# A change to a kernel

A Trainium2 kernel in Tile for eight cores. Each change is traced through the code before it is run; then its result is given, and at the end why.

## The inputs

From the reference program:

~~~python
kernel_name = 'mk_metaformer_d1_conv_nhwc256_r2_0e5ce5'
~~~

The reference program's inputs, by name, type and shape, before any split over the cores:

~~~text
x: bfloat16 [1, 192, 192, 128]
L0_conv_l_pair: bfloat16 [1, 192, 192, 128]
L0_conv_protein_pair: bfloat16 [1, 192, 192, 128]
L0_conv_inter_pair: bfloat16 [1, 192, 192, 128]
L0_conv_z_mask: bfloat16 [1, 192, 192]
L0_conv_ln_g: bfloat16 [128]
L0_conv_ln_b: bfloat16 [128]
L0_conv_lnc_g: bfloat16 [64]
L0_conv_lnc_b: bfloat16 [64]
L0_conv_Wg1: bfloat16 [128, 64]
L0_conv_bg1: bfloat16 [64]
L0_conv_Wg2: bfloat16 [128, 64]
L0_conv_bg2: bfloat16 [64]
L0_conv_Wg3: bfloat16 [128, 64]
L0_conv_bg3: bfloat16 [64]
L0_conv_W1: bfloat16 [128, 64]
L0_conv_b1: bfloat16 [64]
L0_conv_W2: bfloat16 [128, 64]
L0_conv_b2: bfloat16 [64]
L0_conv_W3: bfloat16 [128, 64]
L0_conv_b3: bfloat16 [64]
L0_conv_Wend: bfloat16 [128, 128]
L0_conv_bend: bfloat16 [128]
L0_conv_Wsum: bfloat16 [64, 128]
L0_conv_bsum: bfloat16 [128]
L0_ffn_Wr: bfloat16 [128, 8]
L0_ffn_br: bfloat16 [8]
L0_ffn_W1: bfloat16 [8, 128, 256]
L0_ffn_b1: bfloat16 [8, 256]
L0_ffn_W2: bfloat16 [8, 256, 128]
L0_ffn_b2: bfloat16 [8, 128]
L0_ffn_gamma: bfloat16 [128]
L0_ffn_beta: bfloat16 [128]
~~~

## The kernel

This version passes the check below. Parts that the changes do not touch are left out, as marked.

~~~python
import concourse.bass as bass
import concourse.tile as tile
from concourse import mybir
from concourse.libnrt import PhysicalAddress, logical_to_physical_core_id
from concourse.kernels.custom_comms.operand import get_peer_info
from concourse.masks import make_identity
A = mybir.ActivationFunctionType
ALU = mybir.AluOpType
AX = mybir.AxisListType
BF = mybir.dt.bfloat16
F32 = mybir.dt.float32
I32 = mybir.dt.int32
RG = [list(range(8))]
MAGIC = float(0x5F3759DF)
NTOK = 192 * 192
CAP = 5760.0
def input_shard_spec():
    s = ("core_a", "core_b", "hbm")
    return {
        "x": (None, s, None, None),
        "L0_conv_inter_pair": (None, s, None, None),
        "L0_conv_z_mask": (None, s, None),
        "L0_conv_l_pair": (None, None, s, None),
        "L0_conv_protein_pair": (None, None, s, None),
    }
def kernel(tc, ins, outs):
    nc = tc.nc
    V, S, P, T, SP = nc.vector, nc.scalar, nc.gpsimd, nc.tensor, nc.sync
    out = outs[0]
    pieces = [[(0, 0, 2)], [(0, 2, 6)], [(1, 0, 4)], [(1, 4, 6), (2, 0, 2)], [(2, 2, 6)], [(3, 0, 4)],
              [(3, 4, 6), (4, 0, 2)], [(4, 2, 6)], [(5, 0, 4)], [(5, 4, 6)]]
# ... lines 32 to 34 left out
    ):
        mm_cm = tc.psum_pool(name="mm", bufs=3)
        mmp = mm_cm.__enter__()
        wk = tc.sbuf_pool(name="work", bufs=2)
        wk_cm, wk = wk, wk.__enter__()
        sm_cm = tc.psum_pool(name="small", bufs=1)
        smp = sm_cm.__enter__()
        bank = smp.tile([128, 512], F32, name="bank")
        bank_bc = bank[:, 0:384].bitcast(BF)
        bank_st = bank[:, 384:456].rearrange("p (a s) -> p a s", s=2)
        def mm(n=128, name="mm"):
            return mmp.tile([128, 2, 512], F32, name=name, tag="mm")
        ones = cst.tile([128, 128], BF, name="ones")
# ... lines 48 to 51 left out
        ident = cst.tile([128, 128], BF, name="ident")
# ... lines 53 to 57 left out
        def load_row(v, u, nm):
            t = big.tile([128, 2, 6, 128], BF, name=nm, offset=[32768, 96832, 99904][u])
            SP.dma_start(
                out=t[:], in_=v[1536 * u:1536 * u + 1536, :].rearrange("(h p a) c -> p h a c", h=2, p=128)
            )
            return t
        def load_col(v, u, nm, perm):
            t = wk.tile([96, 2, 8, 128], BF, name=nm, tag="nat", bufs=4)
            if perm:
                for hi in range(2):
                    SP.dma_start(out=t[:, hi], in_=v[:, 8 * u:8 * u + 8, :].rearrange(
                        "(a h b) k c -> h a b k c", h=2, b=4)[hi])
                return t
            SP.dma_start(out=t[:], in_=v[:, 8 * u:8 * u + 8, :].rearrange("(i p) k c -> p i k c", p=96))
            return t
        ET = mybir.EngineType
        x_nat = []
        for u in range(3):
            t = wk.tile([128, 2, 6, 128], BF, name=f"x_nat{u}", tag="nat", bufs=4)
# ... lines 77 to 81 left out
        wraw = big.tile([128, 512], BF, name="wraw", offset=53760)
        w_order = ["Wg1", "W1", "Wg2", "W2", "Wg3", "W3", "Wend"]
        def load_w(n, eng):
            w = ins["L0_conv_" + n]
            pos = 64 * w_order.index(n)
            eng.dma_start(out=wraw[:, pos:pos + w.shape[1]], in_=w[:, :])
        for n in w_order[4:]:
            load_w(n, S)
        bt = cst.tile([8, 128], BF, name="bt")
        gt = cst.tile([4, 128], BF, name="gt")
# ... lines 92 to 102 left out
        inv = cst.tile([128, 1], BF, name="inv")
        V.memset(inv[:], 1.0 / 128)
        ind2 = cst.tile([128, 2], BF, name="ind2")
# ... lines 106 to 108 left out
        warm = cst.tile([128, 8], F32, name="warm")
        S.activation(warm[:, 0:1], inv[:], A.Sigmoid)
        cmat = cst.tile([128, 128], BF, name="cmat")
        V.tensor_scalar(cmat[:], ident[:], 1.0 / 128, None, ALU.subtract)
        cmat64 = cst.tile([64, 64], BF, name="cmat64")
        V.tensor_scalar(cmat64[:], ident[0:64, 0:64], 1.0 / 64, None, ALU.subtract)
        def tr_tile(name, big_slot=False):
            if big_slot:
                return mm(name=name)[:, 0, :].bitcast(BF)
            return smp.tile([128, 1024], BF, name=name, tag="tr", bufs=1)[:]
        lncol = cst.tile([128, 4], F32, name="lncol")
        lnb = cst.tile([128, 2], BF, name="lnb")
        wscl = big.tile([128, 512], BF, name="wscl", offset=54784)
        wc = cst.tile([128, 512], BF, name="wc")
        colb = cst.tile([128, 8], F32, name="colb")
        wss = cst.tile([64, 128], BF, name="wss")
        wsc = cst.tile([128, 128], BF, name="wsc")
        wsraw = cst.tile([64, 128], BF, name="wsraw")
        m_hc = big.tile([128, 3, 768], BF, name="m_hc", offset=49152)
        def load_masks():
            SP.dma_start(out=wsraw[:], in_=ins["L0_conv_Wsum"][:, :])
            for h in range(2):
                SP.dma_start(
                    out=m_hc[64 * h:64 * h + 64],
                    in_=ins["L0_conv_z_mask"][:, :, :].rearrange(
                        "b (u h k) s -> h b u (k s)", u=3, h=2)[h].to_broadcast([64, 3, 768]))
        def prep_a():
            pc = mm(name="pc")[:, 0, :]
            T.matmul(pc[:, 0:4], gt[:], ident[0:4, 0:4], start=True, stop=True)
            V.tensor_copy(lncol[:, 0:2], pc[:, 0:2])
            V.tensor_copy(lncol[0:64, 2:4], pc[0:64, 2:4])
            V.tensor_copy(lnb[:, 0:1], pc[:, 1:2])
            V.tensor_copy(lnb[0:64, 1:2], pc[0:64, 3:4])
            V.tensor_scalar(wscl[:], wraw[:], lncol[:, 0:1], 0.375, ALU.mult, ALU.mult)
            V.tensor_scalar(wss[:], wsraw[:], lncol[0:64, 2:3], None, ALU.mult)
        def prep_b():
            pw = mm(name="pw")
            T.matmul(pw[:, 0, :], cmat[:], wscl[:], start=True, stop=True)
            for h in range(2):
                T.matmul(pw[64 * h:64 * h + 64, 1, 0:128], cmat64[:], wss[:], start=True, stop=True)
            V.tensor_copy(wc[:], pw[:, 0, :])
            V.tensor_copy(wsc[:], pw[:, 1, 0:128])
        def prep_c():
            pm = mm(name="pb")
            pb = pm[:, 0, :]
            T.matmul(pb[:, 0:8], bt[:], ident[0:8, 0:8], start=True, stop=False)
            for j in range(6):
                for h in range(2):
                    T.matmul(pb[64 * h:64 * h + 64, j:j + 1], wraw[:, 64 * j:64 * j + 64], lnb[:, 0:1],
                             start=False, stop=False)
            T.matmul(pb[:, 6:7], wraw[:, 384:512], lnb[:, 0:1], start=False, stop=False)
            T.matmul(pb[:, 7:8], wsraw[:], lnb[0:64, 1:2], start=False, stop=True)
            V.tensor_copy(colb[:], pb[:, 0:8])
        def newton_steps(m, e2, n, dst, eps, gain=1.0):
            m2 = wk.tile([128, 64], F32, name="nwm2", tag="nwm2", bufs=2)[:, :n]
            v = wk.tile([128, 64], F32, name="nwv", tag="nwv", bufs=3)[:, :n]
            y = wk.tile([128, 64], F32, name="nwy", tag="nwy", bufs=2)[:, :n]
            t = wk.tile([128, 64], F32, name="nwt", tag="nwt", bufs=2)[:, :n]
            w = wk.tile([128, 64], F32, name="nww", tag="nww", bufs=2)[:, :n]
            return [
                lambda: S.activation(m2, m, A.Square),
                lambda: V.scalar_tensor_tensor(v, e2, eps, m2, ALU.add, ALU.subtract),
            ] + rsqrt_steps(v, y, t, w, dst, gain)
        def rsqrt_steps(v, y, t, w, dst, gain=1.0):
            steps = [
                lambda: V.tensor_scalar(y.bitcast(I32), v.bitcast(I32), -0.5, MAGIC, ALU.mult, ALU.add),
                lambda: V.scalar_tensor_tensor(t, y, 1.0, y, ALU.mult, ALU.mult),
                lambda: V.tensor_tensor(t, t, v, ALU.mult),
                lambda: V.scalar_tensor_tensor(w, t, -10.0 / 3, t, ALU.add, ALU.mult),
            ]
            if gain == 1.0:
                return steps + [lambda: V.scalar_tensor_tensor(dst, w, 5.0, y, ALU.add, ALU.mult)]
            return steps + [lambda: V.tensor_scalar(w, w, 5.0, gain, ALU.add, ALU.mult),
                            lambda: V.tensor_tensor(dst, w, y, ALU.mult)]
        def rstd_act(m, e2, n, dst, eps):
            m2 = wk.tile([128, 64], F32, name="nwm2", tag="nwm2", bufs=2)[:, :n]
            v = wk.tile([128, 64], F32, name="nwv", tag="nwv", bufs=3)[:, :n]
            S.activation(m2, m, A.Square)
            V.scalar_tensor_tensor(v, e2, eps, m2, ALU.add, ALU.subtract)
            S.activation(m2, v, A.Sqrt)
            with nc.allow_low_precision(reason="the factor is used in bf16"):
                V.reciprocal(dst, m2)
        GX = (1.0 + 1e-5) ** -0.5
        EX = 1e-11 / (1.0 + 1e-5)
        def bcast(rs, h, name, spare=False):
            bc = tr_tile(name)[:, 0:768] if spare else bank_bc
            for a in range(6):
                T.transpose(bc[:, 128 * a:128 * a + 128], rs[:, h, a:a + 1].to_broadcast([128, 128]), ident[:])
            return bc
        queue = []
        values = []
        def main_op():
            if queue:
                queue.pop(0)()
        def gate(xs, gi, vi, dst, at=False):
            G = mm(name="G")
# ... lines 205 to 209 left out
            sg = wk.tile([128, 2, 384], BF, name="sg", tag="sg", bufs=3)
            S.activation(sg[:], G[:, :, 0:384], A.Sigmoid, bias=colb[:, gi:gi + 1])
            def value():
                W = mm(name="Vv")
# ... lines 214 to 227 left out
        d_ab1 = big.tile([96, 2, 8, 192], BF, name="d_ab1", offset=0)
        d_ab2 = big.tile([96, 2, 8, 192], BF, name="d_ab2", offset=6144)
        d_pp = big.tile([96, 2, 8, 192], BF, name="d_pp", offset=12288)
        d_lp = big.tile([96, 2, 8, 192], BF, name="d_lp", offset=18432)
        recv = big.tile([128, 12, 192], BF, name="recv", offset=73728)
        ssum = big.tile([9, 8], F32, name="ssum", offset=96768)
        shared = [d_ab1, d_ab2, d_pp, d_lp, recv, ssum]
        with tc.collective(replica_groups=RG, shared_outs=[t[:] for t in shared], sems=7) as cc:
            sems = cc.sems
            xraw = big.tile([128, 6, 768], BF, name="xraw", offset=78336)
            xs_x = big.tile([128, 24 * 192], BF, name="xs_x", offset=58368)
            s_ab1 = wk.tile([128, 3, 768], BF, name="s_ab1", tag="s_gate", bufs=2)
            s_ab2 = big.tile([128, 3, 768], BF, name="s_ab2", offset=24576)
            abip = big.tile([128, 3, 768], BF, name="abip", offset=67584)
            gm = big.tile([128, 6, 768], BF, name="gm", offset=87552)
            s_g = {"ab1": s_ab1}
            nats, raws, rss, xss, sts, items, later = {}, {}, {}, {}, {}, [], []
            def load(t, u):
                if t == 0:
                    return x_nat[u]
                return load_col((lpv, ppv)[t - 1], u, f"nat{t}_{u}", t == 2)
            def stage_a(i):
# ... lines 250 to 259 left out
                if t == 3:
                    if h == 0:
                        xss[t, u] = wk.tile([128, 1536], BF, name="xs_i", tag="nat", bufs=4)[:]
# ... lines 263 to 265 left out
                else:
                    raw = xraw[:, 2 * u + h] if t == 0 else wk.tile([128, 768], BF, name="rawc", tag="rawc", bufs=13)[:]
# ... lines 268 to 276 left out
            def warm_tr(tr, n):
                for k in range(n):
                    T.transpose(tr[:, 768 + 128 * (k % 2):896 + 128 * (k % 2)], ident[:], ident[:])
            nops, pops, lazy = [], [], []
            def natural_ops():
                s6 = wk.tile([128, 36, 6], F32, name="ns6", tag="ns6", bufs=1)
                d, w, v, y, t, rs = [wk.tile([128, 36], F32, name=m, tag=m, bufs=1) for m in
                                     ("nsd", "nsw", "nsv", "nsy", "nst", "nsr")]
                def col(c):
                    return nats[3, c // 12][:, c // 6 % 2, c % 6]
# ... lines 287 to 298 left out
            def natural(i):
                for ops, n in ((nops, slot_n.get(i, 0)), (pops, int(i in (16, 17, 18)))):
                    for f in ops[:n]:
                        f()
                    del ops[:n]
            sqs = {}
            def stage_sq(i):
                sqs[i] = wk.tile([128, 768], BF, name="sq", tag="sq", bufs=4)
                if i in (10, 12, 15, 17):
                    S.activation(sqs[i][:], raws[i], A.Square)
                elif i in (7, 9, 11, 13):
                    P.tensor_tensor(sqs[i][:], raws[i], raws[i], ALU.mult)
                else:
                    V.tensor_tensor(sqs[i][:], raws[i], raws[i], ALU.mult)
                for _ in range(4 if i < LAG else 1):
                    main_op()
            def stage_st(i):
# ... lines 316 to 322 left out
                if i % 6 == 5:
                    rss[t] = wk.tile([128, 6, 6], BF, name="rs", tag="rs", bufs=2)
# ... lines 325 to 330 left out
            def stage_b(i, late):
                t, u, h = i // 6, i % 6 // 2, i % 2
                while i % 6 == 0 and queue:
                    main_op()
                if h == 0:
                    xss[t, u] = (xs_x[:, 1536 * u:1536 * u + 1536] if t == 0 else
                                 wk.tile([128, 1536], BF, name="xs", tag="xs_c", bufs=2)[:])
                bc = bcast(rss[t], 2 * u + h, "bc", late and h == 1)
                V.tensor_tensor(xss[t, u][:, 768 * h:768 * h + 768], raws[i], bc, ALU.mult)
                main_op()
                if h == 1:
                    items.extend(stage_c(t, u))
            def send_units(dst, src, u, sem):
                n = 0
                for h in range(2):
                    n += cc.remote_dma_broadcast_einops(
                        dst[32 * u:32 * u + 32, h],
                        src[64 * h:64 * h + 64, u].rearrange("c (k n) -> c k n", k=4),
                        remote_sem=sem, rearrange="R (S c) k n -> S (R k) c n")
                return n
            tot = {1: 0, 2: 0, 0: 0}
            def g_ab1(u):
                ab1 = wk.tile([128, 768], BF, name="ab1", tag="ab1", bufs=2)
                gate(xss[0, u], 0, 1, ab1[:])
                def mask():
                    P.tensor_tensor(s_ab1[:, u], ab1[:], m_hc[:, u], ALU.mult)
                    tot[0] += send_units(d_ab1, s_ab1, u, sems[0])
                    if u == 2:
                        cc.wait_inc(sems[0], tot[0], acquire=[d_ab1[:]])
                later.append(mask)
            def g_ab2(u):
                ab2 = wk.tile([128, 768], BF, name="ab2", tag="ab1", bufs=2)
                gate(xss[0, u], 2, 3, ab2[:])
                def mask():
                    P.tensor_tensor(s_ab2[:, u], ab2[:], m_hc[:, u], ALU.mult)
                    if u == 2:
                        n = 0
                        for h in range(2):
                            n += cc.remote_dma_broadcast_einops(
                                d_ab2[:, h], s_ab2[64 * h:64 * h + 64].rearrange("c u (k n) -> c (u k) n", k=4),
                                remote_sem=sems[1], rearrange="R (S c) k n -> S (R k) c n")
                        cc.wait_inc(sems[1], n, acquire=[d_ab2[:]])
                later.append(mask)
            def g_col(t, u):
                if u == 0:
                    s_g[t] = wk.tile([128, 3, 768], BF, name=f"s_c{t}", tag="s_gate", bufs=2)
                dst, sem = (d_lp, sems[3]) if t == 1 else (d_pp, sems[2])
                gate(xss[t, u], 0 if t == 1 else 2, 1 if t == 1 else 3, s_g[t][:, u])
                def send():
                    if t == 2:
                        tot[t] += send_units(dst, s_g[t], u, sem)
                    elif u == 2:
                        for h in range(2):
                            tot[t] += cc.remote_dma_broadcast_einops(
                                dst[:, h], s_g[t][64 * h:64 * h + 64].rearrange("c u (k n) -> c (u k) n", k=4),
                                remote_sem=sem, rearrange="R (S c) k n -> S (R k) c n")
                    if u == 2:
                        cc.wait_inc(sem, tot[t], acquire=[dst[:]])
                later.append(send)
            def g_ab3(u):
                ab3 = wk.tile([128, 768], BF, name="ab3", tag="ab1", bufs=2)
                gate(xss[0, u], 4, 5, ab3[:])
                later.append(lambda: P.tensor_tensor(abip[:, u], ab3[:], m_hc[:, u], ALU.mult))
            def g_ip(u):
                gip = wk.tile([128, 768], BF, name="gip", tag="gip", bufs=2)
                gate(xss[3, u], 0, 1, gip[:], True)
                later.append(lambda: P.tensor_tensor(abip[:, u], abip[:, u], gip[:], ALU.mult))
            def g_e(b):
                E = mm(name="E")
                for j in range(2):
                    c0 = 768 * b + 384 * j
                    T.matmul(E[:, j, 0:384], wc[:, 384:512], xs_x[:, c0:c0 + 384], start=True, stop=True)
                S.activation(gm[:, b].rearrange("p (j n) -> p j n", j=2), E[:, :, 0:384], A.Sigmoid,
                             bias=colb[:, 6:7])
                lazy.append(lambda: P.tensor_tensor(gm[:, b], gm[:, b], maskB[:, 768 * b:768 * b + 768], ALU.mult))
            def stage_c(t, u):
                if t == 0:
                    return [lambda: g_ab1(u), lambda: g_ab2(u)]
                if t == 3:
                    return [lambda: g_ip(u)]
                return [lambda: g_col(t, u)]
            neg = cst.tile([128, 9], BF, name="neg")
            pws = []
            def ffn_prep_a():
                V.memset(wr_raw[:, 8:9], 1.0 / 128)
                V.memset(neg[:], 0.0)
                V.memset(neg[:, 8:9], -1.0)
                P.iota(tie[:], pattern=[[1, 8]], base=0, channel_multiplier=0, allow_small_or_imprecise_dtypes=True)
                P.iota(iot[:], pattern=[[0, 1]], base=0, channel_multiplier=1, allow_small_or_imprecise_dtypes=True)
            def ffn_prep_b():
                pw1 = tr_tile("pw1").bitcast(F32)
                T.matmul(pw1[:, 0:16], b1raw[:], ident[0:16, 0:16], start=True, stop=True)
                T.matmul(pw1[0:9, 16:24], neg[:], wr_raw[:, 0:8], start=True, stop=False)
                T.matmul(pw1[0:9, 16:24], ident[0:8, 0:9], ident[0:8, 0:8], start=False, stop=True)
                T.matmul(pw1[:, 128:256], ones[0:1, :], rows2[:, 0:128], start=True, stop=True)
                T.matmul(pw1[:, 264:265], rows2[:, 128:256], ones[0:1, 0:1], start=True, stop=True)
                T.matmul(pw1[:, 256:264], ones[0:1, :], rows2[:, 256:264], start=True, stop=True)
                pws.append(pw1)
            def ffn_prep_c():
# ... lines 430 to 436 left out
                b2m = cst.tile([8, 1], F32, name="b2m")
# ... lines 438 to 441 left out
            def w1_prep(*qs):
                for q in qs:
                    pq = tr_tile("pq", q > 1).bitcast(F32)
                    T.matmul(pq, cmat[:], w1raw[:].rearrange("p e f -> p (e f)")[:, 512 * q:512 * q + 512],
                             start=True, stop=True)
                    (V.tensor_copy if q > 1 else S.copy)(w1c[:, 512 * q:512 * q + 512], pq)
            w1raw = w2raw = None
            def ffn_loads_a():
                SP.dma_start(out=maskB[:], in_=ins["L0_conv_z_mask"][:, :, :].rearrange("b r s -> b (r s)").to_broadcast([128, 4608]))
                SP.dma_start(out=b1raw[:], in_=ins["L0_ffn_b1"][:, :].rearrange("e (h f) -> (e h) f", h=2))
                SP.dma_start(out=b2raw[:], in_=ins["L0_ffn_b2"][:, :])
                SP.dma_start(out=wr_raw[:, 0:8], in_=ins["L0_ffn_Wr"][:, :])
                SP.dma_start(out=rows2[:, 0:128], in_=ins["L0_ffn_gamma"][:].unsqueeze(0))
                SP.dma_start(out=rows2[:, 128:256], in_=ins["L0_ffn_beta"][:].unsqueeze(0))
                SP.dma_start(out=rows2[:, 256:264], in_=ins["L0_ffn_br"][:].unsqueeze(0))
            def ffn_loads():
                nonlocal w1raw, w2raw
                w1raw = big.tile([128, 8, 256], BF, name="w1raw", offset=24576)
                SP.dma_start(out=w1raw[:], in_=ins["L0_ffn_W1"][:, :, :].rearrange("e d f -> d e f"))
                w2raw = big.tile([128, 8, 2, 128], BF, name="w2raw", offset=28672)
                SP.dma_start(out=w2raw[:], in_=ins["L0_ffn_W2"][:, :, :].rearrange("e (h f) d -> f e h d", h=2))
            b1raw = cst.tile([16, 128], BF, name="b1raw")
            b2raw = cst.tile([8, 128], BF, name="b2raw")
            wr_raw = cst.tile([128, 9], BF, name="wr_raw")
            rows2 = cst.tile([1, 264], BF, name="rows2")
            maskB = cst.tile([128, 24 * 192], BF, name="maskB")
            w1c = big.tile([128, 8 * 256], BF, name="w1c", offset=105472)
            w2c = big.tile([128, 16, 128], BF, name="w2c", offset=109568)
            tie = cst.tile([128, 8], F32, name="tie")
            iot = cst.tile([8, 1], F32, name="iot")
            b2c = cst.tile([8, 4, 128], BF, name="b2c")
            b1c = cst.tile([128, 16], F32, name="b1c")
            rmat = cst.tile([9, 8], F32, name="rmat")
            gammaB = cst.tile([128, 128], F32, name="gammaB")
            brB = cst.tile([128, 8], F32, name="brB")
            betac = cst.tile([128, 1], F32, name="betac")
            e_ab2 = big.tile([96, 2, 16, 96], BF, name="e_ab2", offset=36864)
            blk = big.tile([96, 2, 8, 192], BF, name="blk", offset=43008)
            w2mean = cst.tile([128, 16], F32, name="w2mean")
            def w2_mean(q):
                V.tensor_reduce(w2mean[:, 4 * q:4 * q + 4], w2raw[:].rearrange("p e h d -> p (e h) d")[:, 4 * q:4 * q + 4],
                                AX.X, ALU.add)
            def einsum(k):
                hi, cg = k // 2, k % 2
                B = mm(name="B")
                for cq in range(4):
                    c = 4 * cg + cq
                    o = B[0:96, cq // 2, (cq % 2) * 192:(cq % 2) * 192 + 192]
                    for hk in range(2):
                        T.matmul(o, e_ab2[:, hk, 2 * c + hi], d_lp[:, hk, c], start=hk == 0, stop=False)
                    for hk in range(2):
                        T.matmul(o, d_pp[:, hk, c, 96 * hi:96 * hi + 96], d_ab1[:, hk, c],
                                 start=False, stop=hk == 1)
                dst = blk[:, hi, 4 * cg:4 * cg + 4].rearrange("p (j c) n -> p j (c n)", j=2)
                S.copy(dst[:, 0], B[0:96, 0, 0:384])
                V.tensor_copy(dst[:, 1], B[0:96, 1, 0:384])
                if cg == 0:
                    return
                n = cc.remote_dma_broadcast_einops(recv[64 * hi:64 * hi + 64], blk[:, hi], remote_sem=sems[4 + hi],
                                                   rearrange="R (S i) c j -> S (R c) i j")
                if hi == 1:
                    for h in range(2):
                        cc.wait_inc(sems[4 + h], n, acquire=[recv[64 * h:64 * h + 64]])
            def ab2_in(q):
                sh, g = q // 2, q % 2
                tr = tr_tile("tre", True)
                for k in range(8):
                    c, hi = 4 * g + k // 2, k % 2
                    T.transpose(tr[0:96, 96 * k:96 * k + 96],
                                d_ab2[:, hi, c].rearrange("p (m s) -> p s m", s=2)[:, sh], ident[0:96, 0:96])
                dst = e_ab2[:, sh, 8 * g:8 * g + 8].rearrange("p f n -> p (f n)")
                S.copy(dst, tr[0:96, 0:768])
# ... lines 514 to 516 left out
            LAG = 11
# ... lines 518 to 520 left out
            for j in range(18):
                slot_st.setdefault(j + (3 if j < 9 else 2), []).append(j)
            slot_n = {3: 1, 4: 1, 5: 2, 6: 2, 7: 1, 8: 1, 9: 5, 10: 8, 11: 5, 12: 5, 13: 5, 14: 11, 15: 4, 16: 4, 17: 4, 18: 4, 19: 2}
            prep = {3: load_masks, 6: prep_a, 7: prep_b, 10: prep_c, 16: ffn_loads_a, 18: ffn_loads, 20: ffn_prep_a,
                    27: ffn_prep_b, 28: ffn_prep_c}
            order_cm = tc.manual_schedule(engines={ET.PE, ET.Activation, ET.DVE, ET.Pool, ET.SP})
            order_cm.__enter__()
            if True:
# ... lines 529 to 531 left out
                for n in w_order[:4]:
                    load_w(n, SP)
                i = 0
                natural_ops()
                while i < 33 or items or idle or later or queue or values or extra or lazy:
                    now, later = later, []
                    ready, items[:] = items[:], []
                    if i % 2 == 0 and 8 <= i + 6 < 18:
                        nats[(i + 6) // 6, (i + 6) % 6 // 2] = load((i + 6) // 6, (i + 6) % 6 // 2)
                    if i in (0, 2, 4):
# ... lines 542 to 549 left out
                    for f in now:
                        f()
                    if i >= 21 and lazy:
                        lazy.pop(0)()
                    natural(i)
# ... lines 555 to 559 left out
                    if ready:
                        ready.pop(0)()
                    elif idle and (0, 2) in xss and i > LAG + 6:
                        idle.pop(0)()
                    for j in slot_st.get(i, ()):
                        stage_st(j)
                    if 10 <= i < 18:
                        warm_tr(tr, {10: 22, 11: 8, 12: 8, 13: 8, 14: 8, 15: 6, 16: 4, 17: 3}[i])
                    if i >= 17 and extra:
                        extra.pop(0)()
                    if 29 <= i < 33:
# ... lines 571 to 586 left out
                P.tensor_tensor(w2c[:], w2raw[:].rearrange("p e h d -> p (e h) d"),
                                w2mean[:].unsqueeze(2).to_broadcast([128, 16, 128]), ALU.subtract)
            wk_cm.__exit__(None, None, None)
            wk_cm = tc.sbuf_pool(name="work2", bufs=2, reuse_waits="tile")
            wk = wk_cm.__enter__()
            x1, xs1, x1b = [None] * 6, [None] * 6, [None] * 6
            tb = smp.tile([128, 1024], BF, name="tb", tag="tr", bufs=1)
            lgt = tb[:].bitcast(F32)[0:9, 0:384]
            spare = tb[:].bitcast(F32)[:, 384:512]
            lsum = cst.tile([9, 1], F32, name="lsum")
            def busy_pe(n, src=None):
                for k in range(n):
                    T.matmul(spare, ones[:], (ident if src is None else src)[:, 0:128], start=True, stop=True)
            tl = {}
            def t_bs(u):
                Bs = wk.tile([128, 768], BF, name="Bs", tag="Bs", bufs=3)
                V.tensor_tensor(Bs[:], recv[:, 4 * u:4 * u + 4].rearrange("p i j -> p (i j)"), abip[:, u], ALU.add)
                tl["Bs", u] = Bs
            def t_bq(u):
                Bs = tl["Bs", u]
                Bq = wk.tile([128, 768], BF, name="Bq", tag="sq", bufs=3)
                if u != 1:
                    V.tensor_tensor(Bq[:], Bs[:], Bs[:], ALU.mult)
                else:
                    S.activation(Bq[:], Bs[:], A.Square)
                tl["Bq", u] = Bq
            def t_st(u):
                Bs, Bq = tl["Bs", u], tl["Bq", u]
                st = bank[:, 384 + 24 * u:408 + 24 * u].rearrange("p (s a h) -> p s a h", s=2, h=2)
                for a in range(6):
                    T.matmul(st[:, 0, a, :], Bs[:, 128 * a:128 * a + 128], ind2[:], start=True, stop=True)
                    T.matmul(st[:, 1, a, :], Bq[:, 128 * a:128 * a + 128], ind2[:], start=True, stop=True)
            def t_r1(u0, u1, between=()):
                n = u1 - u0
                st = bank[:, 384 + 24 * u0:384 + 24 * u1].rearrange("p (u s a) -> p u s a", u=n, s=2)
                rbm, m2, v = [wk.tile([128, n, 12], t, name=f"{m}{u0}", bufs=1)
                              for m, t in (("rbm", BF), ("rm2", F32), ("rv", F32))]
                S.activation(m2[:], st[:, :, 0], A.Square)
                V.scalar_tensor_tensor(v[:], st[:, :, 1], 1e-5, m2[:], ALU.add, ALU.subtract)
                for g, *b in between:
                    g(*b)
# ... lines 628 to 632 left out
            def t_bn(*units):
                bcs = mm(name="bcB")
                for k, u in enumerate(units):
                    rbm, bc = tl["rbm", u], bcs[:, k, :].bitcast(BF)[:, 0:768]
                    for a in range(6):
                        for h in range(2):
                            T.transpose(bc[64 * h:64 * h + 64, 128 * a:128 * a + 128],
                                        rbm[:, a, h:h + 1].to_broadcast([128, 64]), ident[:])
                for k, u in enumerate(units):
                    tl["bc", u] = bcs[:, k, :].bitcast(BF)[:, 0:768]
            def t_bnv(u):
                Bn = wk.tile([128, 768], BF, name="Bn", tag="Bn", bufs=3)
                V.tensor_tensor(Bn[:], tl["Bs", u][:], tl["bc", u], ALU.mult)
                tl["Bn", u] = Bn
            def t_p2(u, h):
                hs = slice(64 * h, 64 * h + 64)
                P2 = mm(name="P2")
                for j in range(2):
                    T.matmul(P2[:, j, 0:384], wsc[hs], tl["Bn", u][hs, 384 * j:384 * j + 384], start=True, stop=True)
                t1 = wk.tile([128, 768], BF, name="t1", tag="t1", bufs=3)
                S.activation(t1[:].rearrange("p (j n) -> p j n", j=2), P2[:, :, 0:384], A.Identity,
                             bias=colb[:, 7:8])
                tl["t", u, h] = t1
            def t_x1(u, h):
                b = 2 * u + h
                tmp = wk.tile([128, 768], BF, name="tmp", tag="tmp", bufs=2)
                V.tensor_tensor(tmp[:], tl["t", u, h][:], gm[:, b], ALU.mult)
                x1[b] = wk.tile([128, 768], BF, name=f"x1_{b}", bufs=1)
                V.tensor_tensor(x1[b][:], tmp[:], xraw[:, b], ALU.add)
            def t_sq(u, h):
                sq1 = wk.tile([128, 768], BF, name="sq1", tag="sq", bufs=3)
                S.activation(sq1[:], x1[2 * u + h][:], A.Square)
                tl["sq", u, h] = sq1
            def t_st2(u, h):
                b = 2 * u + h
                if h == 0:
                    tl["st2", u] = bank[:, 456 + 24 * (u % 2):480 + 24 * (u % 2)].rearrange("p (a s) -> p a s", s=2)
                st2 = tl["st2", u]
                for a in range(6):
                    T.matmul(st2[:, 6 * h + a, 0:1], x1[b][:, 128 * a:128 * a + 128], inv[:], start=True, stop=True)
                    T.matmul(st2[:, 6 * h + a, 1:2], tl["sq", u, h][:, 128 * a:128 * a + 128], inv[:], start=True, stop=True)
            def t_r2(u):
                st2 = tl["st2", u]
                r1 = wk.tile([128, 2, 6], BF, name="r1", tag="rs", bufs=3)
                rstd_act(st2[:, :, 0], st2[:, :, 1], 12, r1[:].rearrange("p h a -> p (h a)"), 1e-5)
                tl["r", u] = r1
            def t_xs(u):
                bcs = mm(name="bcB")
                for h in range(2):
                    bc1 = bcs[:, h, :].bitcast(BF)[:, 0:768]
                    for a in range(6):
                        T.transpose(bc1[:, 128 * a:128 * a + 128], tl["r", u][:, h, a:a + 1].to_broadcast([128, 128]), ident[:])
                for h in range(2):
                    b = 2 * u + h
                    xs1[b] = wk.tile([128, 768], BF, name=f"xs1_{b}", bufs=1)
                    V.tensor_tensor(xs1[b][:], x1[b][:], bcs[:, h, :].bitcast(BF)[:, 0:768], ALU.mult)
            def t_lg(b):
                for j in range(12):
                    T.matmul(lgt[:, 64 * b:64 * b + 64], wr_raw[:], xs1[b][:, 64 * j:64 * j + 64],
                             start=j == 0, stop=j == 11)
            def x1_tr(b):
                Xp = mm(name="Xp")[:, 0, :].bitcast(BF)
                for q in range(6):
                    T.transpose(Xp[:, 128 * q:128 * q + 128], tl["x1e", b][:].rearrange("p (t a) -> p a t", a=6)[:, q], ident[:])
                tl["Xp", b] = Xp
            def x1_ev(b, cp):
                x1b[b] = wk.tile([128, 768], BF, name=f"x1b{b}", bufs=1)
                cp(x1b[b][:], tl["Xp", b][:, 0:768])
            def x1_out(b):
                x1_tr(b)
                x1_ev(b, S.copy)
            def x1_beta(b, eng):
                x1e = wk.tile([128, 768], BF, name="x1e", tag="x1e", bufs=5)
                eng.tensor_scalar(x1e[:], x1[b][:], betac[:, 0:1], None, ALU.add)
                tl["x1e", b] = x1e
            def t_busy(n):
                for k in range(n):
                    T.matmul(pz[:, 0, 0:128], ones[:], ident[:], start=True, stop=True)
            def exp_table():
                S.activation(warm[0:9, 2:3], warm[0:9, 0:1], A.Exp, scale=0.0)
# ... lines 713 to 721 left out
            ]:
                f(*a)
            V.tensor_reduce(lsum[:], lgt, AX.X, ALU.add)
            n = cc.remote_dma_broadcast_einops(ssum[:], lsum[:], remote_sem=sems[6], repeat="R p c -> S p (R c)")
            cc.wait_inc(sems[6], n, acquire=[ssum[:]])
# ... lines 727 to 729 left out
            stot = cst.tile([9, 1], F32, name="stot")
            V.tensor_reduce(stot[:], ssum[:], AX.X, ALU.add)
            lg = bank[:, 480:488]
            busy_pe(12)
            T.matmul(lg, stot[:].to_broadcast([9, 128]), rmat[:], start=True, stop=True)
            sm = cst.tile([128, 64], F32, name="sm")
            lgs = sm[:, 0:8]
            V.tensor_tensor(lgs, lg, brB[:], ALU.add)
            mx8 = sm[:, 8:16]
            rw = sm[:, 16:24]
            mxx = cst.tile([128, 1], F32, name="mxx")
            V.tensor_reduce(mxx[:], lgs, AX.X, ALU.max, negate=True)
            ss = cst.tile([128, 2], F32, name="ss")
            S.activation(rw, lgs, A.Exp, bias=mxx[:], accum_out=ss[:, 0:1])
            for b in range(3, 6):
                x1_tr(b)
# ... lines 746 to 750 left out
            idx = cst.tile([128, 8], mybir.dt.uint32, name="idx")
            V.max_index(out=idx[:], in_max=mx8, in_values=rw)
            tw = cst.tile([128, 8], F32, name="tw")
            V.tensor_scalar(tw[:, 0:1], mx8[:, 0:1], -1.0, None, ALU.mult)
            S.activation(sm[:, 48:56], mx8, A.Exp, bias=tw[:, 0:1], accum_out=tw[:, 1:2])
            x1_ev(4, V.tensor_copy)
            V.reciprocal(tw[:, 4:5], tw[:, 1:2])
            V.tensor_tensor(tw[:, 5:6], sm[:, 49:50], sm[:, 48:49], ALU.subtract)
            S.activation(tw[:, 6:7], tw[:, 5:6], A.Exp, scale=tw[:, 4:5])
            x1_ev(5, V.tensor_copy)
            V.tensor_scalar(tw[:, 7:8], tw[:, 6:7], 1.0, None, ALU.add)
            V.reciprocal(tw[:, 2:3], tw[:, 7:8])
            V.tensor_tensor(tw[:, 3:4], tw[:, 6:7], tw[:, 2:3], ALU.mult)
# ... lines 764 to 767 left out
            w1s = cst.tile([128, 2, 256], BF, name="w1s")
            w2s = cst.tile([128, 2, 256], BF, name="w2s")
            b1s = cst.tile([128, 2, 2], F32, name="b1s")
# ... lines 771 to 775 left out
            idf = cst.tile([128, 2], F32, name="idf")
            V.tensor_copy(idf[:], idx[:, 0:2])
            wd2 = cst.tile([8, 2], F32, name="wd2")
            for k in range(2):
                V.tensor_scalar(wd2[:, k:k + 1], iot[:], idf[0:8, k:k + 1], tw[0:8, 2 + k:3 + k], ALU.is_equal, ALU.mult)
            wd = cst.tile([8, 1], BF, name="wd")
            V.tensor_tensor(wd[:], wd2[:, 0:1], wd2[:, 1:2], ALU.add)
            es = [V.value_load(idx[0:1, k:k + 1], min_val=0, max_val=7) for k in range(2)]
            for k, e in enumerate(es):
# ... lines 785 to 789 left out
            pf = h_cm.__enter__().tile([128, 4096], F32, name="pf")
            ot = [big.tile([128, 6, 128], BF, name=f"ot{b}", offset=78336 + 1536 * b) for b in range(6)]
            w1f = w1s[:].rearrange("p k f -> p (k f)")
            w2f = w2s[:].rearrange("p k f -> p (k f)")
            b1f = b1s[:].rearrange("p k h -> p (k h)")
            hts, us, fin = {}, {}, {}
            hn = 0
            def width(k):
                return sum(q1 - q0 for _, q0, q1 in pieces[k])
            def hidden(k, f):
                nonlocal hn
                n = 128 * width(k)
                H = pf[:, 512 * (hn % 3):512 * (hn % 3) + n]
                hn += 1
                o = 0
                for b, q0, q1 in pieces[k]:
                    xv1 = xs1[b][:].rearrange("p (t a) -> p a t", a=6)[:, q0:q1]
                    T.matmul(H[:, o:o + 128 * (q1 - q0)], w1f[:, 128 * f:128 * f + 128], xv1, start=True, stop=True)
                    o += 128 * (q1 - q0)
                ht = wk.tile([128, 4, 128], BF, name=f"ht{f}", tag=f"ht{f}", bufs=3)
                S.activation(ht[:].rearrange("p a t -> p (a t)")[:, 0:n], H, A.Gelu, bias=b1f[:, f:f + 1])
                hts[k, f] = ht
            def second(k, lo, hi):
                n = width(k)
                U = pf[:, 1536 + 512 * (k % 4):2048 + 512 * (k % 4)].rearrange("p (a c) -> p a c", c=128)
                us[k] = U
                cols = [(b, q) for b, q0, q1 in pieces[k] for q in range(q0, q1)]
                for a in range(lo, hi):
                    if a == 0:
                        T.matmul(U[:, 0:n], wd[:].to_broadcast([8, 128]), b2c[:, 0:n], start=True, stop=False)
                    b, q = cols[a]
                    T.matmul(U[:, a], xs1[b][:].rearrange("p (t a) -> p a t", a=6)[:, q], cmat[:], start=False, stop=False)
                    for f in range(4):
                        T.matmul(U[:, a], hts[k, f][:, a], w2f[:, 128 * f:128 * f + 128], start=False,
                                 stop=f == 3 and a == n - 1)
            groups = [[0], [1], [2], [3], [4], [5], [6], [7], [8, 9]]
            place = {k: (g, sum(width(m) for m in ks if m < k)) for g, ks in enumerate(groups) for k in ks}
            s6s = {}
            def stats(k):
                g, o = place[k]
                if o == 0:
                    s6s[g] = wk.tile([128, 8, 6], F32, name="s6", tag="s6", bufs=2)
                return [lambda a=a: V.bn_stats(s6s[g][:, o + a], us[k][:, a]) for a in range(width(k))]
            def chain(g):
                nq, s6 = sum(width(k) for k in groups[g]), s6s[g]
                d = wk.tile([128, 16], F32, name="dd", tag="dd", bufs=2)
                v, y, t, w = [wk.tile([128, 64], F32, name=m, tag=m, bufs=2)[:, :nq] for m in ("fv", "fy", "ft", "fw")]
                rf = wk.tile([128, 8], F32, name="rf", tag="rf", bufs=3)
                for k in groups[g]:
                    fin[k] = rf[:, place[k][1]:]
                return [
                    lambda: V.scalar_tensor_tensor(d[:, 0:nq], s6[:, 0:nq, 1], -128.0, s6[:, 0:nq, 4], ALU.mult, ALU.mult),
                    lambda: V.scalar_tensor_tensor(d[:, 8:8 + nq], s6[:, 0:nq, 2], 128 * 1e-5, s6[:, 0:nq, 5], ALU.add, ALU.add),
                    lambda: V.tensor_tensor(v, d[:, 0:nq], d[:, 8:8 + nq], ALU.add),
                ] + rsqrt_steps(v, y, t, w, rf[:, 0:nq])
            def final(k):
                z = wk.tile([128, 4, 128], BF, name="z", tag="z", bufs=2)
                ops = [
                    lambda a=a: V.scalar_tensor_tensor(z[:, a], us[k][:, a], fin[k][:, a:a + 1], gammaB[:], ALU.mult, ALU.mult)
                    for a in range(width(k))
                ]
                o = 0
                for b, q0, q1 in pieces[k]:
                    ops.append(lambda b=b, q0=q0, q1=q1, o=o: V.tensor_tensor(
                        ot[b][:, q0:q1], z[:, o:o + q1 - q0], x1b[b][:].rearrange("p (a c) -> p a c", c=128)[:, q0:q1], ALU.add))
                    o += q1 - q0
                return ops
            def run(*lists):
                lists = [list(x) for x in lists]
                while any(lists):
                    for x in lists:
                        if x:
                            x.pop(0)()
            def layer_norm(k):
                run(stats(k))
                if k == 0:
                    run(chain(0))
                    run(final(0))
                elif k == 1:
                    run(chain(1))
                elif k < 8:
                    run(chain(k), final(k - 1))
                elif k == 9:
                    run(chain(8), final(7))
                    run(final(8))
                    run(final(9))
            if True:
                def idle_pe(n):
                    for j in range(n):
                        T.matmul(pf[:, 3584:3712], ones[:], ident[:], start=True, stop=True)
                for k in range(len(pieces) + 1):
                    nq = width(k - 1) if k else 0
                    for f in range(4):
                        if k < len(pieces):
                            hidden(k, f)
                        idle_pe({(0, 1): 4, (0, 3): 4}.get((k, f), 0))
                        if k == 1 and f == 2:
                            second(0, 0, nq)
                        if f and k > 1:
                            second(k - 1, (f - 1) * nq // 3, f * nq // 3)
                    if k:
                        layer_norm(k - 1)
            order_cm.__exit__(None, None, None)
        alls = [big.tile([128, 8, 768], BF, name=f"all{k}", offset=12288 * k) for k in range(6)]
        with tc.collective(replica_groups=RG, shared_outs=[t[:] for t in alls], sems=len(pieces)) as cc:
            gsem = cc.sems
            ov = out[:, :, :, :].rearrange("b (r v) s c -> (b r) (v s c)", v=24).rearrange(
                "r (w p n) -> w p r n", w=6, p=128)
            for arm in tc.SwitchCoreId([mybir.EngineType.Pool, mybir.EngineType.SP], n=128):
                r = arm.logical % 8
                t0 = arm.logical - r
                def core(q):
                    return PhysicalAddress.from_phys(logical_to_physical_core_id(t0 + q, arm.node_id_4),
                                                     node_id=arm.node_id_4)
                if r != 0:
                    dst = core(0)
                    mask = get_peer_info(arm.pa, dst).peer_dma_mask
                    for k, segs in enumerate(pieces):
                        for b, q0, q1 in segs:
                            cc.remote_dma(alls[b][:, r, 128 * q0:128 * q1], ot[b][:, q0:q1].rearrange("p a c -> p (a c)"),
                                          remote_sem=gsem[k], pid=dst.pnc,
                                          routing_id=dst.rid, dma_engine_mask=mask)
                else:
                    cc.wait_entry_barrier(synchronizes=[])
                    n = 0
                    for q in range(1, 8):
                        n += bin(get_peer_info(core(q), arm.pa).peer_dma_mask).count("1")
                    for k, segs in enumerate(pieces):
                        cc.wait_inc(gsem[k], n * len(segs), acquire=[alls[b][:, :, 128 * q0:128 * q1] for b, q0, q1 in segs])
                        for b, q0, q1 in segs:
                            SP.dma_start(out=ov[b][:, 0, 128 * q0:128 * q1], in_=ot[b][:, q0:q1].rearrange("p a c -> p (a c)"))
                            SP.dma_start(out=ov[b][:, 1:8, 128 * q0:128 * q1], in_=alls[b][:, 1:8, 128 * q0:128 * q1])
        h_cm.__exit__(None, None, None)
        wk_cm.__exit__(None, None, None)
~~~

## The check

Each version is built for the chip and then run in the instruction-level simulator with its race detector on. The run must end, and the outputs must be finite and agree with the reference within bounds. A version can fail by a data race, a semaphore race, a deadlock, NaN or inf, wrong values, a read of memory that it has not written, or a refusal by the build. The simulator fills memory that was never written with NaN and refuses most reads of bytes that still belong to an earlier tile. Tile gives a tile its slot at its first write; tiles of one tag take their slots in the order in which the code first writes them, while other ready work may be reordered; a deadlock over slots is found when the kernel is built.

## Change 1, to the kernel above

~~~diff
--- before.py
+++ after.py
@@ -793,7 +793,8 @@
             w2f = w2s[:].rearrange("p k f -> p (k f)")
             b1f = b1s[:].rearrange("p k h -> p (k h)")
             hts, us, fin = {}, {}, {}
-            hn = 0
+            hn, late = 0, None
+            junk = wk.tile([128, 128], BF, name="junk", bufs=1)
             def width(k):
                 return sum(q1 - q0 for _, q0, q1 in pieces[k])
             def hidden(k, f):
@@ -810,26 +811,34 @@
                 S.activation(ht[:].rearrange("p a t -> p (a t)")[:, 0:n], H, A.Gelu, bias=b1f[:, f:f + 1])
                 hts[k, f] = ht
             def second(k, lo, hi):
-                n = width(k)
                 U = pf[:, 1536 + 512 * (k % 4):2048 + 512 * (k % 4)].rearrange("p (a c) -> p a c", c=128)
                 us[k] = U
                 cols = [(b, q) for b, q0, q1 in pieces[k] for q in range(q0, q1)]
                 for a in range(lo, hi):
-                    if a == 0:
-                        T.matmul(U[:, 0:n], wd[:].to_broadcast([8, 128]), b2c[:, 0:n], start=True, stop=False)
                     b, q = cols[a]
+                    T.matmul(U[:, a], wd[:].to_broadcast([8, 128]), b2c[:, a], start=True, stop=False)
                     T.matmul(U[:, a], xs1[b][:].rearrange("p (t a) -> p a t", a=6)[:, q], cmat[:], start=False, stop=False)
                     for f in range(4):
-                        T.matmul(U[:, a], hts[k, f][:, a], w2f[:, 128 * f:128 * f + 128], start=False,
-                                 stop=f == 3 and a == n - 1)
+                        T.matmul(U[:, a], hts[k, f][:, a], w2f[:, 128 * f:128 * f + 128], start=False, stop=f == 3)
             groups = [[0], [1], [2], [3], [4], [5], [6], [7], [8, 9]]
             place = {k: (g, sum(width(m) for m in ks if m < k)) for g, ks in enumerate(groups) for k in ks}
             s6s = {}
+            shared = [0 if g == 0 else 2 if g < 8 else 3 for g in range(len(groups))]
+            sqs = {}
+            def squares(k, lo, hi):
+                g, o = place[k]
+                for a in range(lo, hi):
+                    if o + a >= shared[g]:
+                        break
+                    if o + a == 0:
+                        sqs[g] = wk.tile([128, 4], F32, name="sq4", tag="sq4", bufs=3)
+                    S.activation(junk[:], us[k][:, a], A.Square, accum_out=sqs[g][:, o + a:o + a + 1])
             def stats(k):
                 g, o = place[k]
                 if o == 0:
                     s6s[g] = wk.tile([128, 8, 6], F32, name="s6", tag="s6", bufs=2)
-                return [lambda a=a: V.bn_stats(s6s[g][:, o + a], us[k][:, a]) for a in range(width(k))]
+                return [lambda a=a: V.bn_stats(s6s[g][:, o + a], us[k][:, a]) for a in range(width(k))
+                        if o + a >= shared[g]]
             def chain(g):
                 nq, s6 = sum(width(k) for k in groups[g]), s6s[g]
                 d = wk.tile([128, 16], F32, name="dd", tag="dd", bufs=2)
@@ -837,10 +846,12 @@
                 rf = wk.tile([128, 8], F32, name="rf", tag="rf", bufs=3)
                 for k in groups[g]:
                     fin[k] = rf[:, place[k][1]:]
+                m = shared[g]
                 return [
-                    lambda: V.scalar_tensor_tensor(d[:, 0:nq], s6[:, 0:nq, 1], -128.0, s6[:, 0:nq, 4], ALU.mult, ALU.mult),
-                    lambda: V.scalar_tensor_tensor(d[:, 8:8 + nq], s6[:, 0:nq, 2], 128 * 1e-5, s6[:, 0:nq, 5], ALU.add, ALU.add),
-                    lambda: V.tensor_tensor(v, d[:, 0:nq], d[:, 8:8 + nq], ALU.add),
+                    lambda: V.scalar_tensor_tensor(d[:, m:nq], s6[:, m:nq, 1], -128.0, s6[:, m:nq, 4], ALU.mult, ALU.mult),
+                    lambda: V.scalar_tensor_tensor(d[:, 8 + m:8 + nq], s6[:, m:nq, 2], 128 * 1e-5, s6[:, m:nq, 5], ALU.add, ALU.add),
+                ] + ([lambda: V.tensor_scalar(v[:, 0:m], sqs[g][:, 0:m], 128 * 1e-5, None, ALU.add)] if m else []) + [
+                    lambda: V.tensor_tensor(v[:, m:nq], d[:, m:nq], d[:, 8 + m:8 + nq], ALU.add),
                 ] + rsqrt_steps(v, y, t, w, rf[:, 0:nq])
             def final(k):
                 z = wk.tile([128, 4, 128], BF, name="z", tag="z", bufs=2)
@@ -861,14 +872,17 @@
                         if x:
                             x.pop(0)()
             def layer_norm(k):
+                nonlocal late
                 run(stats(k))
                 if k == 0:
                     run(chain(0))
                     run(final(0))
                 elif k == 1:
                     run(chain(1))
+                    late = final(1)
+                    run(late[:2])
                 elif k < 8:
-                    run(chain(k), final(k - 1))
+                    run(chain(k), late[2:] if k == 2 else final(k - 1))
                 elif k == 9:
                     run(chain(8), final(7))
                     run(final(8))
@@ -887,6 +901,8 @@
                             second(0, 0, nq)
                         if f and k > 1:
                             second(k - 1, (f - 1) * nq // 3, f * nq // 3)
+                        if f > 1 and k > 1:
+                            squares(k - 1, f - 2, 3 if k == len(pieces) and f == 3 else f - 1)
                     if k:
                         layer_norm(k - 1)
             order_cm.__exit__(None, None, None)
@@ -915,9 +931,10 @@
                     for q in range(1, 8):
                         n += bin(get_peer_info(core(q), arm.pa).peer_dma_mask).count("1")
                     for k, segs in enumerate(pieces):
+                        for b, q0, q1 in segs:
+                            SP.dma_start(out=ov[b][:, 0, 128 * q0:128 * q1], in_=ot[b][:, q0:q1].rearrange("p a c -> p (a c)"))
                         cc.wait_inc(gsem[k], n * len(segs), acquire=[alls[b][:, :, 128 * q0:128 * q1] for b, q0, q1 in segs])
                         for b, q0, q1 in segs:
-                            SP.dma_start(out=ov[b][:, 0, 128 * q0:128 * q1], in_=ot[b][:, q0:q1].rearrange("p a c -> p (a c)"))
                             SP.dma_start(out=ov[b][:, 1:8, 128 * q0:128 * q1], in_=alls[b][:, 1:8, 128 * q0:128 * q1])
         h_cm.__exit__(None, None, None)
         wk_cm.__exit__(None, None, None)
~~~

### Trace

1. Hunks in diff order.
 - `hn, late = 0, None` and `junk`: a new `wk` tile [128,128] bf16, one slot, 256 B per partition.
 - `second`: the bias matmul becomes one per column `a`, on `U[:, a]` with `b2c[:, a]` and `start=True`. `n` goes.
 - `shared`, `sqs`, `squares`: a per-group count of columns moved to ScalarE, and a new tag `sq4` (bufs 3, [128,4] fp32).
 - `stats`: keeps `bn_stats` only for `o + a >= shared[g]`.
 - `chain`: `m = shared[g]`. Columns `m:nq` use `s6`, columns `0:m` use `sqs[g]`.
 - `layer_norm`: two ops of `final(1)` run at k=1, the rest at k=2.
 - Piece loop: calls `squares` for f>1, k>1.
 - Output arm: the local `ot` stores move ahead of `cc.wait_inc`.

2. New names. `late` is bound in `kernel` and `layer_norm` declares it nonlocal; `stage_b(i, late)` has its own parameter. `shared` replaces the list of exchange tiles, but that list was consumed by `shared_outs=[t[:] for t in shared]` when the first collective opened. `sqs` replaces a dict used in `stage_sq`, whose calls belong to the earlier schedule loop. No printed later reader wants the old values. The growth from `junk` and `sq4` is some 300 B before padding; no total can be formed from the printed lines.

3. PSUM in `second`. `U` is 512 fp32 columns at 1536 + 512*(k%4), exactly one bank of 2 KiB. Does the second column's `start=True` destroy the first column? The Trainium skill's PSUM page says `first_mm` clears the written bits over the whole bank for the quadrants written, not the data. For a=0 the order is bias (start), `cmat` matmul, four `w2f` matmuls; only then does a=1 start. Column 0 gets no further accumulation, so losing its bits costs nothing. Column 1 finds its own bits set by its own bias matmul, and matmuls complete in program order. Operands: `wd` broadcast is [8,128] and `b2c[:, a]` is [8,128], giving 128x128 output. The sums are as before.

4. Bank sharing. ScalarE reads column 0 of `us[k]` while PE is about to write columns 2 and 3 of `U` in the same bank. Both are accesses to the one tile `pf`, and Tile serializes pairs of engines on one bank within a tensor. The same holds for `bn_stats` on VectorE after `squares` on ScalarE. `idle_pe` writes columns 3584 to 3712, bank 7, outside all `U` slots (1536 to 3583). No unordered pair appears.

5. Operand legality of `squares`. ScalarE reads fp32 PSUM and writes bf16 SBUF, with an fp32 [128,1] accumulator, the same form as `S.activation(rw, lgs, A.Exp, ..., accum_out=ss[:, 0:1])`. `junk` is rewritten by one engine only and never read.

6. Arithmetic of the two variance forms. The `s6` form gives M2 even + M2 odd + 128e-5 - 128*mean_even*mean_odd. With a total mean of zero that equals the sum of squares plus 128e-5. The new form is the accumulated sum of squares plus `128 * 1e-5`. They agree wherever `sqs` is filled.

7. Which columns of `sqs` get filled? `pieces` has ten entries, six on its first line and four on its second; widths are 2,4,4,4,4,4,4,4,4,2. `shared` is [0, 2,2,2,2,2,2,2, 3] for nine groups; the last group is [8, 9], so `place[8]` is (8,0) and `place[9]` is (8,4), nq=6.

8. First trips. k=1 makes no call, and group 0 has m=0, so its `tensor_scalar` is left out and `v[:, 0:2]` comes from `s6`. k=2 handles piece 1: f=1 writes column 0 by `second(1,0,1)`, f=2 column 1, f=3 columns 2 and 3. `squares(1,0,1)` at f=2 allocates `sq4` and writes column 0. At f=3 `squares(1,1,2)` writes column 1. m=2, so both are present; `stats(1)` covers columns 2 and 3. Middle trip k=5 (piece 4) is identical.

9. Trip k=9 handles piece 8, group 8, m=3. f=2: `squares(8,0,1)` writes `sqs[8]` column 0. f=3: the upper bound is `3 if k == len(pieces) and f == 3 else f - 1`; `len(pieces)` is 10 and k is 9, so the bound is 2, and `squares(8,1,2)` writes column 1. Column 2 is not written here.

10. Can trip k=10 supply it? It handles piece 9, with o=4. f=2: a=0 gives 4 >= 3, break. f=3: `squares(9,1,3)`, a=1 gives 5 >= 3, break. The special bound 3 is thus spent on a piece that has no shared column. `stats(8)` skips a=0,1,2 because `o + a >= 3` is required, so `bn_stats` does not cover column 2 either.

11. The reader: `layer_norm(9)` runs `chain(8)`, whose third op is `V.tensor_scalar(v[:, 0:m], sqs[g][:, 0:m], 128 * 1e-5, ...)` with m=3. It reads `sqs[8][:, 2:3]`, four bytes per partition that no instruction wrote under this tile. Could the slot's earlier owner have left a value? `sq4` tiles for groups 1 to 7 have only columns 0 and 1 written, and a leftover would belong to an earlier tile, whose bytes the simulator refuses. Otherwise the bytes are either an older pool's data or NaN fill. Every case is an illegitimate read, on every schedule and every core.

12. Remaining places. `final(1)` has five ops (four scalings, one addition); `late[:2]` and `late[2:]` keep their order, and `fin[1]` is set by `chain(1)` before. `late` is assigned at k=1, ahead of its use at k=2. The `ot` stores lost only their position behind `cc.wait_inc`, whose acquire names `alls`, not `ot`; writes to `ot` come from local VectorE operations, which Tile tracks. The entry barrier still precedes them.

13. Weighing. The matmul regrouping, bank sharing and moved stores close. The missing square of column 2 of piece 8 is certain, and is met at `chain(8)` in the last layer norm, before any output of that group. Were the bytes plain NaN fill, the bad value would spread into `rf`, but the unwritten read comes first. The forecast is a read of bytes that this tile never wrote.

Verdict before the run: it reads memory that it has not written, or goes out of bounds (chance of passing: 3 in 100).

### Result

The version read memory that it had not written, or went out of bounds.

~~~text
concourse.bass_interp.WorkerFailure: Worker process crashed during simulation: 1 (exit code 1), 2 (exit code 1), 3 (exit code 1), 4 (exit code 1), 5 (exit code 1), 6 (exit code 1), 7 (exit code 1), 8 (exit code 1)
Worker 1 raised RuntimeError: Attempt to read data for sbuf tensor sq4_2881 (id: 362) accessed memory that's partially uninitialized
(The other workers' errors are in this exception's `raised`, and on stderr.)
~~~

## Trying a fix

Steps 9 to 11 found this fault. The message's sq4_2881 is, by the trace, `sqs[8]`: columns 0 and 1 written, column 2 not, hence "partially uninitialized". The bound 3 belongs to trip k=9, where `squares` handles piece 8.

~~~diff
--- before.py
+++ after.py
@@ -903,5 +903,5 @@
                             second(k - 1, (f - 1) * nq // 3, f * nq // 3)
                         if f > 1 and k > 1:
-                            squares(k - 1, f - 2, 3 if k == len(pieces) and f == 3 else f - 1)
+                            squares(k - 1, f - 2, 3 if k == len(pieces) - 1 and f == 3 else f - 1)
                     if k:
                         layer_norm(k - 1)
~~~

At k=9, f=3 the call becomes `squares(8, 1, 3)`, after `second(8, 2, 4)` has written columns 2 and 3, so all three entries that `chain(8)` reads exist. At k=10 both calls break at 4 and 5, with no read. One more ScalarE read of `pf` is ordered by Tile, and no space is added. The remaining risk is a fault hidden behind this read, in the per-column `start=True` sums or the moved stores; both trace clean. Chance of passing: 93 in 100.

The patched version passed the check.

The run confirms that with three columns of piece 8 squared at k=9 the kernel passes the check; the patched version was not run on a chip. It cures the fault, adds no explicit wait (Tile orders the one added ScalarE read) and gives up nothing of the change. The per-column `start=True` sums and the moved `ot` stores passed with it, but no run tested either alone. The printed lines show no other place to mend.

## Why change 1 failed

The rule comes from the check: a read like this `V.tensor_scalar` may not cover bytes that its tile never wrote. Before the change `stats` made one `bn_stats` call for every column of a piece, so all that `chain` read in `s6` had been written. The change splits the columns between `squares` and `stats`. `squares` stops at `shared[g]`, but nothing makes the bounds passed to it reach that count, on which both `stats` and `chain` rely.

A chip's output would be harmed: by the code, stale SBUF would become the variance of column 2 of piece 8, giving a wrong scale in its output (not run).

The trace in hindsight. The forecast was right, and by the real cause. Step 9 decided it: "k is 9, so the bound is 2". Step 10 holds too: it showed that trip k=10 does not fill the column and that `bn_stats` does not cover it either. One comparison in step 5 is false: the cited `S.activation(rw, lgs, ...)` reads and writes fp32 in SBUF (`sm`), so it is a precedent for the accumulator only, not for a PSUM input or a bf16 output; the patched version keeps the body of `squares` and passes.

Step 11 left open what the unwritten bytes hold; the message settles it as uninitialized data. The matmul regrouping, the shared bank and the moved `ot` stores are also in the patched version, which passed the check. Step 2 places the calls of `stage_sq` in the earlier loop, and those calls are in left-out lines; the cause does not rest on them. The trace named no second fault.

To carry over. When work on some columns is divided between two producers by a count that varies per group, tabulate for each group, with the real loop index, which columns each producer writes. Check especially that a last-trip special case lands on the piece that owns the extra column, since the loop may lag by one.
